# A change to a kernel

A Trainium2 kernel in Tile for eight cores. Each change is traced through the code before it is run; then its result is given, and at the end why.

## The inputs

From the reference program:

~~~python
kernel_name = 'mk_flamingo_gated_d1_seqx_r2_54b98f'
~~~

The reference program's inputs, by name, type and shape, before any split over the cores:

~~~text
x: bfloat16 [32, 256, 512]
ctx_1024: bfloat16 [32, 256, 512]
g_xattn: bfloat16 [1]
g_ffn: bfloat16 [1]
L0_xattn_Wq: bfloat16 [512, 512]
L0_xattn_bq: bfloat16 [512]
L0_xattn_Wk: bfloat16 [512, 512]
L0_xattn_bk: bfloat16 [512]
L0_xattn_Wv: bfloat16 [512, 512]
L0_xattn_bv: bfloat16 [512]
L0_xattn_Wo: bfloat16 [512, 512]
L0_xattn_bo: bfloat16 [512]
L0_ffn_clip_x: bfloat16 [1]
L0_ffn_clip_down: bfloat16 [1]
L0_ffn_w_gate: bfloat16 [1408, 512]
L0_ffn_w_up: bfloat16 [1408, 512]
L0_ffn_w_down: bfloat16 [512, 1408]
~~~

## The kernel

This version passes the check below. Lines that stand in the diff are not repeated here, as marked.

~~~python
from contextlib import ExitStack
import ml_dtypes
import numpy as np
import concourse.bass as bass
from concourse import mybir
from concourse.replica_groups import get_dma_mask_from_physical, logical_to_physical_core_id
F32 = mybir.dt.float32
BF16 = mybir.dt.bfloat16
AF = mybir.ActivationFunctionType
ALU = mybir.AluOpType
AX = mybir.AxisListType
ENG = mybir.EngineType
MAGIC = 12582912.0
GROUPS = [list(range(8))]
ALL = ("core_a", "core_b", "hbm")
WG, WU, WL, WD, SC, SDB, BLOB = 0, 512, 1024, 1408, 2112, 2120, 2248
def input_shard_spec():
    return {
        "x": (ALL, None, None),
        "ctx_1024": (ALL, None, None),
        "L0_ffn_w_gate": (ALL, None),
        "L0_ffn_w_up": (ALL, None),
        "L0_ffn_w_down": (ALL, None),
    }
def _const_table():
    t = np.zeros((128, 128 + 128 + 6), np.float32)
    t[:, :128] = np.eye(128)
    for q in range(96):
        for r in range(8):
            t[q, 128 + r * 16 + q % 16] = 1.0
        t[q, 256 + q // 16] = 1.0
    return t
def kernel(tc, ins, outs):
    nc = tc.nc
    out = outs[0][:, :, :]
    ins = {k: a[tuple(slice(None) for _ in a.shape)] for k, a in ins.items()}
    es = ExitStack()
# ... lines 38 to 100 stand in the diff
    gsrc = cst.tile([128, 4], BF16, name="gsrc")
    for k, n in enumerate(("g_xattn", "g_ffn", "L0_ffn_clip_x", "L0_ffn_clip_down")):
        nc.gpsimd.dma_start(gsrc[:, k : k + 1], ins[n].unsqueeze(0).broadcast_to([128, 1]))
    wg_sb = p1.tile([128, 512], BF16, name="wg_sb")
# ... lines 105 to 194 stand in the diff
        b, et = units[u]
        q0 = b * 256
        s = ps_s.tile([128, 2, 2, 256], F32, name="s")
        for kt in range(2):
            for j in range(2):
                r = 32 * (2 * jp + j)
                nc.tensor.matmul(
                    s[:, j, kt, :],
                    kT[r : r + 32, et, q0 + kt * 128 : q0 + kt * 128 + 128],
                    qT[r : r + 32, et, q0 : q0 + 256],
                    start=True, stop=True, tile_position=(r, 0),
                )
        pt = pp.tile([128, 2, 2, 256], BF16, name="pt", bufs=4)
        nc.scalar.activation(pt[:], s[:], AF.Exp, scale=SCALE)
        pts[u, jp] = pt
# ... lines 210 to 216 stand in the diff
                for j in range(4):
                    h = et * 4 + j
                    lhs = v[:, 2 * b + kt, h * 32 : h * 32 + 32] if part == 0 else ones_b[:]
                    nc.tensor.matmul(
                        o[32 * j : 32 * j + 32, part, :], lhs, pts[u, j // 2][:, j % 2, kt, :],
                        start=kt == 0, stop=kt == 1, tile_position=(0, 32 * j),
                    )
        return o
    def normalise(u, o):
        b, et = units[u]
        rl = pp.tile([128, 256], F32, name="rl", bufs=2)
        rr = pp.tile([128, 256], F32, name="rr", bufs=2)
        nc.scalar.activation(rl[:], o[:, 1, :], AF.Ln)
# ... lines 230 to 236 stand in the diff
        for et in range(4):
            nc.tensor.matmul(
                ps[:], oT[:, et, (t % 2) * 128 : (t % 2) * 128 + 128], wT["Wo"][:, et, :], start=et == 0, stop=et == 3
            )
        nc.vector.scalar_tensor_tensor(x2[:, t, :], ps[:], tgx, x2[:, t, :], ALU.mult, ALU.add)
    def ln2(b):
        mv, rs = layernorm_stats(x2[:, 2 * b : 2 * b + 2], 2, "2")
        y = raw.tile([128, 2, 512], F32, name="y", tag="raw")
        ys[b] = y
        for k, t in enumerate((2 * b, 2 * b + 1)):
            nc.vector.tensor_scalar(y[:, k, :], x2[:, t, :], mv[:, k, 0:1], rs[:, k : k + 1], ALU.subtract, ALU.mult)
            nc.vector.tensor_reduce(ymx[:, t : t + 1], y[:, k, :], AX.X, ALU.max, apply_absolute_value=True)
    units = [(b, et) for et in range(4) for b in range(2)] + [(b, et) for b in (2, 3) for et in range(4)]
    done = set()
    fills = []
    def run(name):
        while name not in done:
            n, f = fills.pop(0)
            f()
            done.add(n)
    def some(k):
        for _ in range(k):
            if fills:
# ... lines 260 to 287 stand in the diff
        nfill = 2 if i < 8 else 1
# ... lines 289 to 311 stand in the diff
        nc.vector.tensor_reduce(mine[:], pt[:], AX.X, ALU.max)
        with tc.collective(replica_groups=GROUPS, shared_outs=[got[:]], sems=1) as cc:
            inc = cc.remote_dma_broadcast_einops(got[:], mine[:], remote_sem=cc.sems[0], repeat="R p f -> S p (R f)")
# ... lines 315 to 368 stand in the diff
    nc.vector.tensor_scalar(sh[:], pb[:], cld, None, ALU.mult)
# ... lines 370 to 390 stand in the diff
    nsem = 8
    with tc.collective(replica_groups=GROUPS, shared_outs=[recv[:]], sems=nsem) as cc:
        for arm in tc.SwitchCoreId([ENG.Pool, ENG.SP], n=128):
            rank = arm.logical % 8
            base = arm.logical - rank
            node = arm.node_id_4
            def phys(r):
                return logical_to_physical_core_id(base + r, node)
            if rank == 0:
                cc.wait_entry_barrier(synchronizes=[recv[:]])
                inc = sum(bin(get_dma_mask_from_physical(phys(r), int(arm))).count("1") for r in range(1, 8))
                for t in range(8):
                    cc.wait_inc(cc.sems[t], inc, acquire=[recv[:, t]])
                    nc.sync.dma_start(ov[t, :, 0, :], obuf[:, t, :])
                    nc.sync.dma_start(ov[t, :, 1:8, :], recv[:, t])
            else:
                me = int(arm)
                dst = phys(0)
                for t in range(8):
                    cc.remote_dma(
# ... lines 411 to 455 stand in the diff
        nc.vector.tensor_copy(blob[:, SDB : SDB + 128].bitcast(F32), pd[:])
        with tc.collective(replica_groups=GROUPS, shared_outs=[every[:]], sems=1) as cc:
            inc = cc.remote_dma_broadcast_einops(every[:], blob[:], remote_sem=cc.sems[0], repeat="R p f -> S p R f")
            cc.wait_inc(cc.sems[0], inc, acquire=[every[:]])
        for g in range(2):
            for c in range(3):
                o = WL + g * 48 + c * 16
                for ht in range(4):
                    nc.gpsimd.tensor_copy(
# ... lines 465 to 470 stand in the diff
        nc.vector.tensor_tensor(
            lm[:], jmask[0:96, :].rearrange("p (r j) -> p r j", r=8), es_f[0:96, :, 2:3].broadcast_to([96, 8, 16]), ALU.mult
        )
# ... lines 474 to 480 stand in the diff
~~~

## The check

Each version is built for the chip and then run in the instruction-level simulator with its race detector on. The run must end, and the outputs must be finite and agree with the reference within bounds. A version can fail by a data race, a semaphore race, a deadlock, NaN or inf, wrong values, a read of memory that it has not written, or a refusal by the build. The simulator fills memory that was never written with NaN and refuses most reads of bytes that still belong to an earlier tile. Tile gives a tile its slot at its first write; tiles of one tag take their slots in the order in which the code first writes them, while other ready work may be reordered; a deadlock over slots is found when the kernel is built.

## Change 1, to the kernel above

~~~diff
--- before.py
+++ after.py
@@ -38,63 +38,67 @@
     with es:
         _body(tc, nc, ins, out, es)
 def _body(tc, nc, ins, out, es):
-    es.enter_context(tc.manual_schedule(engines={ENG.PE, ENG.Activation}))
+    es.enter_context(tc.manual_schedule(engines={ENG.PE, ENG.Activation, ENG.DVE}))
     x_d = ins["x"].rearrange("b s d -> (b s) d")
     c_d = ins["ctx_1024"].rearrange("b s d -> (b s) d")
     es.enter_context(nc.allow_non_contiguous_dma("small bias loads"))
     es.enter_context(nc.allow_low_precision("bf16 matmul operands"))
     cst = es.enter_context(tc.tile_pool(name="cst", bufs=1))
-    nc.scalar.preload_act_table_set("natural_log_exp_and_others")
+    small = es.enter_context(tc.tile_pool(name="small", bufs=2))
+    wk = es.enter_context(tc.tile_pool(name="wk", bufs=2))
+    ps_mm = es.enter_context(tc.tile_pool(name="ps_mm", bufs=2, space=bass.MemoryType.PSUM))
+    ps_s = es.enter_context(tc.tile_pool(name="ps_s", bufs=2, space=bass.MemoryType.PSUM))
+    ps_o = es.enter_context(tc.tile_pool(name="ps_o", bufs=2, space=bass.MemoryType.PSUM))
     ident_b = cst.tile([128, 128], BF16, name="ident_b")
     tab = cst.tile([128, 262], F32, name="tab")
     ident_d = nc.inline_tensor(np.eye(128, dtype=ml_dtypes.bfloat16), name="ident_d")
     tab_d = nc.inline_tensor(_const_table(), name="tab_d")
-    nc.gpsimd.dma_start(ident_b[:], ident_d[:, :])
     ident_f = tab[:, 0:128]
     jmask = tab[:, 128:256]
     gmask = tab[:, 256:262]
     ones_b = cst.tile([128, 32], BF16, name="ones_b")
-    nc.vector.memset(ones_b[:], 1.0)
     ones_row = cst.tile([1, 128], F32, name="ones_row")
-    nc.vector.memset(ones_row[:], 1.0)
     eps_c = cst.tile([128, 1], F32, name="eps_c")
-    nc.vector.memset(eps_c[:], 1e-5)
     magic_c = cst.tile([128, 1], F32, name="magic_c")
-    nc.vector.memset(magic_c[:], MAGIC)
     every = cst.tile([128, 8, BLOB], BF16, name="every")
     wleft = cst.tile([128, 2, 3, 4, 128], BF16, name="wleft")
     x2 = cst.tile([128, 8, 512], F32, name="x2")
     sgs = cst.tile([128, 2, 11], F32, name="sgs")
     gates = cst.tile([128, 4], F32, name="gates")
-    small = es.enter_context(tc.tile_pool(name="small", bufs=2))
+    hbuf = cst.tile([128, 11, 1024], BF16, name="hbuf")
+    hmx = cst.tile([128, 22], F32, name="hmx")
+    ymx = cst.tile([128, 8], F32, name="ymx")
+    qT = cst.tile([128, 4, 1024], BF16, name="qT")
     ph1 = ExitStack()
     p1 = ph1.enter_context(tc.tile_pool(name="p1", bufs=1))
     ld = ph1.enter_context(tc.tile_pool(name="ld", bufs=2))
-    pp = ph1.enter_context(tc.tile_pool(name="pp", bufs=3))
-    ps_mm = ph1.enter_context(tc.tile_pool(name="ps_mm", bufs=2, space=bass.MemoryType.PSUM))
-    ps_s = ph1.enter_context(tc.tile_pool(name="ps_s", bufs=2, space=bass.MemoryType.PSUM))
-    ps_o = ph1.enter_context(tc.tile_pool(name="ps_o", bufs=2, space=bass.MemoryType.PSUM))
+    pp = ph1.enter_context(tc.tile_pool(name="pp", bufs=2))
     raw = ph1.enter_context(tc.tile_pool(name="raw", bufs=4))
     def raw_tile(name):
         return raw.tile([128, 4, 512], BF16, name=name, tag="raw")
     xv = x_d.rearrange("(t p) d -> p t d", p=128)
     x_h = [raw_tile("x0"), raw_tile("x1")]
-    cT = [p1.tile([128, 4, 512], BF16, name=f"cT{h}") for h in range(2)]
+    cT = p1.tile([128, 4, 1024], BF16, name="cT")
+    xT = p1.tile([128, 4, 1024], BF16, name="xT")
     wT = {n: p1.tile([128, 4, 512], BF16, name=f"T_{n}") for n in ("Wk", "Wq", "Wv", "Wo")}
-    def load_w(n):
-        nc.sync.dma_start_transpose(wT[n][:], ins["L0_xattn_" + n])
+    def load_w(n, r0, r1):
+        nc.sync.dma_start_transpose(wT[n][:, :, r0:r1], ins["L0_xattn_" + n][r0:r1, :])
+    def load_c(r0, r1):
+        nc.sync.dma_start_transpose(cT[:, :, r0:r1], c_d[r0:r1, :])
     nc.scalar.dma_start(x_h[0][:, 0:2], xv[:, 0:2])
     nc.scalar.dma_start(x_h[0][:, 2:4], xv[:, 2:4])
-    load_w("Wk")
-    nc.sync.dma_start_transpose(cT[0][:], c_d[0:512, :])
-    load_w("Wq")
-    load_w("Wv")
-    nc.sync.dma_start_transpose(cT[1][:], c_d[512:1024, :])
-    load_w("Wo")
+    nc.gpsimd.dma_start(ident_b[:], ident_d[:, :])
     bias = {}
-    for n in ("bq", "bk"):
+    for n in ("bk", "bq"):
         bias[n] = cst.tile([128, 4], BF16, name=f"sb_{n}")
         nc.gpsimd.dma_start(bias[n][:], ins["L0_xattn_" + n].rearrange("(t p) -> p t", p=128))
+    load_w("Wk", 0, 128)
+    load_c(0, 256)
+    load_w("Wq", 0, 128)
+    load_c(256, 512)
+    load_w("Wv", 0, 512)
+    load_w("Wk", 128, 512)
+    load_w("Wq", 128, 512)
     for n in ("bv", "bo"):
         bias[n] = cst.tile([128, 512], BF16, name=f"sb_{n}")
         nc.gpsimd.dma_start(bias[n][:], ins["L0_xattn_" + n].unsqueeze(0).broadcast_to([128, 512]))
@@ -105,90 +109,94 @@
     wu_sb = p1.tile([128, 512], BF16, name="wu_sb")
     wl_sb = p1.tile([96, 512], BF16, name="wl_sb")
     wd_sb = p1.tile([64, 1408], BF16, name="wd_sb")
-    nc.scalar.dma_start(x_h[1][:], xv[:, 4:8])
+    nc.sync.dma_start(x_h[1][:], xv[:, 4:8])
+    load_c(512, 1024)
     nc.sync.dma_start(wg_sb[:], ins["L0_ffn_w_gate"][0:128, :])
     nc.sync.dma_start(wu_sb[:], ins["L0_ffn_w_up"][0:128, :])
     nc.sync.dma_start(wl_sb[0:48, :], ins["L0_ffn_w_gate"][128:176, :])
     nc.sync.dma_start(wl_sb[48:96, :], ins["L0_ffn_w_up"][128:176, :])
     nc.sync.dma_start(wd_sb[:], ins["L0_ffn_w_down"][:, :])
+    load_w("Wo", 0, 512)
     nc.sync.dma_start(tab[:], tab_d[:, :])
-    gf = small.tile([128, 4], F32, name="gf")
-    nc.scalar.activation(gf[:, 0:2], gsrc[:, 0:2], AF.Exp, scale=2.0)
-    nc.scalar.activation(gf[:, 2:4], gsrc[:, 2:4], AF.Exp, scale=-1.0)
-    nc.vector.tensor_scalar(gf[:], gf[:], 1.0, None, ALU.add)
-    gr = small.tile([128, 4], F32, name="gr")
-    nc.vector.reciprocal(gr[:], gf[:])
-    nc.vector.tensor_scalar(gates[:, 0:2], gr[:, 0:2], -2.0, 1.0, ALU.mult, ALU.add)
-    nc.vector.tensor_scalar(gates[:, 2:4], gr[:, 2:4], 1.0 / 127.0, None, ALU.mult)
+    nc.scalar.preload_act_table_set("natural_log_exp_and_others")
+    nc.vector.memset(eps_c[:], 1e-5)
+    nc.vector.memset(ones_b[:], 1.0)
+    nc.vector.memset(ones_row[:], 1.0)
+    nc.vector.memset(magic_c[:], MAGIC)
+    tgbo = p1.tile([128, 512], F32, name="tgbo")
     tgx, tgf, clx, cld = (gates[:, k : k + 1] for k in range(4))
+    def make_gates():
+        gf = small.tile([128, 4], F32, name="gf")
+        nc.scalar.activation(gf[:, 0:2], gsrc[:, 0:2], AF.Exp, scale=2.0)
+        nc.scalar.activation(gf[:, 2:4], gsrc[:, 2:4], AF.Exp, scale=-1.0)
+        nc.vector.tensor_scalar(gf[:], gf[:], 1.0, None, ALU.add)
+        gr = small.tile([128, 4], F32, name="gr")
+        nc.vector.reciprocal(gr[:], gf[:])
+        nc.vector.tensor_scalar(gates[:, 0:2], gr[:, 0:2], -2.0, 1.0, ALU.mult, ALU.add)
+        nc.vector.tensor_scalar(gates[:, 2:4], gr[:, 2:4], 1.0 / 127.0, None, ALU.mult)
+        nc.gpsimd.tensor_scalar(tgbo[:], bias["bo"][:], tgx, None, ALU.mult)
+        for t in range(8):
+            nc.gpsimd.tensor_tensor(x2[:, t, :], x_h[t // 4][:, t % 4, :], tgbo[:], ALU.add)
     def layernorm_stats(src, nt, tag):
         st = small.tile([128, nt, 6], F32, name="st" + tag)
         mv = small.tile([128, nt, 2], F32, name="mv" + tag)
         for t in range(nt):
             nc.vector.bn_stats(st[:, t, :], src[:, t, :])
+        for t in range(nt):
             nc.vector.bn_aggr(mv[:, t, :], st[:, t, :])
         lnv = small.tile([128, nt], F32, name="lnv" + tag)
         rs = small.tile([128, nt], F32, name="rs" + tag)
         nc.scalar.activation(lnv[:], mv[:, :, 1], AF.Ln, bias=eps_c[:])
         nc.scalar.activation(rs[:], lnv[:], AF.Exp, scale=-0.5)
         return mv, rs
-    trp = ph1.enter_context(tc.tile_pool(name="trp", bufs=2))
-    xT = [None, None]
-    qT = cst.tile([128, 4, 1024], BF16, name="qT")
     kT = p1.tile([128, 4, 1024], BF16, name="kT")
     v = p1.tile([128, 8, 512], BF16, name="v")
-    def transpose_rows(src, dst, ntile, eng):
-        for d2 in range(2):
-            ps = ps_mm.tile([128, 2, 128 * ntile], BF16, name="tp", tag="mm")
-            for k in range(2):
-                for t in range(ntile):
-                    nc.tensor.transpose(
-                        ps[:, k, 128 * t : 128 * t + 128],
-                        src[:, t, (2 * d2 + k) * 128 : (2 * d2 + k) * 128 + 128],
-                        ident_b[:],
-                    )
-            dv = dst[:, 2 * d2 : 2 * d2 + 2, :]
-            if eng == "v":
-                nc.vector.tensor_copy(dv, ps[:])
-            else:
-                nc.scalar.copy(dv, ps[:])
-    def proj_T(wt, src, dst, b, half, et, eng):
-        tok0 = 512 * half
-        ps = ps_mm.tile([128, 512], F32, name="pj", tag="mm")
+    def evac(eng, dst, ps):
+        if eng == "v":
+            nc.vector.tensor_copy(dst, ps)
+        else:
+            nc.scalar.copy(dst, ps)
+    xns = {}
+    def ln1(b):
+        src = x_h[b // 2][:, 2 * (b % 2) : 2 * (b % 2) + 2]
+        mv, rs = layernorm_stats(src, 2, "1")
+        xn = ld.tile([128, 2, 512], BF16, name="xn")
+        for t in range(2):
+            nc.vector.tensor_scalar(
+                xn[:, t, :], src[:, t, :], mv[:, t, 0:1], rs[:, t : t + 1], ALU.subtract, ALU.mult
+            )
+        xns[b] = xn
+    def xtr(b, eng):
+        ps = ps_mm.tile([128, 4, 256], BF16, name="tp", tag="mm")
+        for dt in range(4):
+            for t in range(2):
+                nc.tensor.transpose(
+                    ps[:, dt, 128 * t : 128 * t + 128], xns[b][:, t, dt * 128 : dt * 128 + 128], ident_b[:]
+                )
+        evac(eng, xT[:, :, b * 256 : b * 256 + 256], ps[:])
+    def proj(n, src, dst, b, et, tok0, ntok, eng):
+        ps = ps_mm.tile([128, ntok], F32, name="pj", tag="mm")
         for dt in range(4):
             nc.tensor.matmul(
-                ps[:], wt[:, dt, et * 128 : et * 128 + 128], src[:, dt, :], start=dt == 0, stop=dt == 3,
+                ps[:], wT[n][:, dt, et * 128 : et * 128 + 128], src[:, dt, tok0 : tok0 + ntok],
+                start=dt == 0, stop=dt == 3,
             )
+        dv = dst[:, et, tok0 : tok0 + ntok]
         if eng == "v":
-            nc.vector.tensor_scalar(dst[:, et, tok0 : tok0 + 512], ps[:], b[:, et : et + 1], None, ALU.add)
+            nc.vector.tensor_scalar(dv, ps[:], b[:, et : et + 1], None, ALU.add)
         else:
-            nc.scalar.activation(dst[:, et, tok0 : tok0 + 512], ps[:], AF.Identity, bias=b[:, et : et + 1])
-    def proj_k(half, et, eng="v"):
-        proj_T(wT["Wk"], cT[half], kT, bias["bk"], half, et, eng)
-    def proj_q(half, et, eng="v"):
-        proj_T(wT["Wq"], xT[half], qT, bias["bq"], half, et, eng)
+            nc.scalar.activation(dv, ps[:], AF.Identity, bias=b[:, et : et + 1])
+    def proj_k(et, tok0, ntok=512, eng="v"):
+        proj("Wk", cT, kT, bias["bk"], et, tok0, ntok, eng)
+    def proj_q(et, tok0, ntok=512, eng="v"):
+        proj("Wq", xT, qT, bias["bq"], et, tok0, ntok, eng)
     def proj_v(t):
         ps = ps_mm.tile([128, 512], F32, name="pv", tag="mm")
         for dt in range(4):
             nc.tensor.matmul(
-                ps[:], cT[t // 4][:, dt, (t % 4) * 128 : (t % 4) * 128 + 128], wT["Wv"][:, dt, :],
-                start=dt == 0, stop=dt == 3,
+                ps[:], cT[:, dt, t * 128 : t * 128 + 128], wT["Wv"][:, dt, :], start=dt == 0, stop=dt == 3,
             )
         nc.vector.tensor_tensor(v[:, t, :], ps[:], bias["bv"][:], ALU.add)
-    def ln1(half, eng):
-        t0 = 4 * half
-        mv, rs = layernorm_stats(x_h[half], 4, "1")
-        xn = ld.tile([128, 4, 512], BF16, name="xn")
-        for t in range(4):
-            nc.vector.tensor_scalar(
-                xn[:, t, :], x_h[half][:, t, :], mv[:, t, 0:1], rs[:, t : t + 1], ALU.subtract, ALU.mult
-            )
-        xT[half] = trp.tile([128, 4, 512], BF16, name="xT", tag="T")
-        return lambda: transpose_rows(xn[:, 0:4], xT[half], 4, eng)
-    tgbo = p1.tile([128, 512], F32, name="tgbo")
-    nc.vector.tensor_scalar(tgbo[:], bias["bo"][:], tgx, None, ALU.mult)
-    for t in range(8):
-        nc.gpsimd.tensor_tensor(x2[:, t, :], x_h[t // 4][:, t % 4, :], tgbo[:], ALU.add)
     SCALE = 1.0 / float(np.sqrt(32.0))
     pts, oTs = {}, {}
     def scores(u, jp):
@@ -210,7 +218,7 @@
     def weighted(u):
         b, et = units[u]
         if et == 0:
-            oTs[b] = pp.tile([128, 4, 256], BF16, name="oT", bufs=3)
+            oTs[b] = pp.tile([128, 4, 256], BF16, name="oT", bufs=2)
         o = ps_o.tile([128, 2, 256], F32, name="o")
         for part in range(2):
             for kt in range(2):
@@ -230,7 +238,6 @@
         nc.scalar.activation(rr[:], rl[:], AF.Exp, scale=-1.0)
         nc.vector.tensor_tensor(oTs[b][:, et, :], o[:, 0, :], rr[:], ALU.mult)
     ys = [None] * 4
-    ymx = cst.tile([128, 8], F32, name="ymx")
     def wo(t):
         ps = ps_mm.tile([128, 512], F32, name="po", tag="mm")
         oT = oTs[t // 2]
@@ -260,28 +267,33 @@
                 run(fills[0][0])
     def add(name, f, *a):
         fills.append((name, lambda: f(*a)))
-    add("x0", ln1(0, "s"))
-    add("k00", proj_k, 0, 0, "s")
-    add("q00", proj_q, 0, 0, "v")
+    ln1(0)
+    xtr(0, "s")
+    proj_k(0, 0, 256, "s")
+    proj_q(0, 0, 256, "v")
+    ln1(1)
+    scores(0, 0)
+    scores(0, 1)
+    xtr(1, "v")
+    proj_k(0, 256, 256)
+    proj_q(0, 256, 256)
+    make_gates()
+    fw, scales = ffn_weights(tc, nc, ps_mm, p1, small, wk, every, wleft, sgs, wg_sb, wu_sb, wl_sb, wd_sb,
+                     ident_f, jmask, gmask)
     for t in range(4):
         add(f"v{t}", proj_v, t)
     for et in range(1, 4):
-        add(f"k0{et}", proj_k, 0, et)
-        add(f"q0{et}", proj_q, 0, et)
-    run("q00")
-    add("x1", ln1(1, "v"))
+        add(f"k0{et}", proj_k, et, 0)
+        add(f"q0{et}", proj_q, et, 0)
+        if et < 3:
+            add(f"ln1{et}", ln1, et + 1)
+            add(f"xtr{et}", xtr, et + 1, "v")
     for et in range(4):
-        add(f"k1{et}", proj_k, 1, et)
-        add(f"q1{et}", proj_q, 1, et)
+        add(f"k1{et}", proj_k, et, 512)
+        add(f"q1{et}", proj_q, et, 512)
         if et == 0:
             for t in range(4, 8):
                 add(f"v{t}", proj_v, t)
-    fw = ffn_weights(tc, nc, ps_mm, p1, small, cst, every, wleft, sgs, wg_sb, wu_sb, wl_sb, wd_sb,
-                     ident_b, ident_f, jmask, gmask)
-    for k, f in enumerate(fw):
-        add(f"fw{k}", f)
-    scores(0, 0)
-    scores(0, 1)
     nu = len(units)
     for i in range(nu):
         b, et = units[i]
@@ -289,23 +301,34 @@
         some(nfill)
         if i + 1 < nu:
             b1, e1 = units[i + 1]
-            run(f"q{b1 // 2}{e1}")
+            if i:
+                run(f"q{b1 // 2}{e1}" if e1 or b1 > 1 else "v1")
             scores(i + 1, 0)
             some(nfill - 1)
             scores(i + 1, 1)
         run(f"v{2 * b + 1}")
+        if i >= 4 and fw:
+            fw.pop(0)()
         o = weighted(i)
         normalise(i, o)
-        if et == 3:
-            for t in (2 * b, 2 * b + 1):
+        if i >= 2 and units[i - 2][1] == 3:
+            bb = units[i - 2][0]
+            for t in (2 * bb, 2 * bb + 1):
                 fills.insert(t % 2, (f"wo{t}", lambda t=t: wo(t)))
-            fills.insert(2, (f"ln{b}", lambda b=b: ln2(b)))
+            fills.insert(2, (f"ln{bb}", lambda bb=bb: ln2(bb)))
+    while fw:
+        fw.pop(0)()
     while fills:
         some(1)
-    def allreduce_max(cols, ps_pool, tag):
+    wo(6)
+    wo(7)
+    ln2(3)
+    nc.scalar.preload_act_table_set("silu_and_others")
+    scales()
+    def allreduce_max(cols, tag):
         m = small.tile([128, 1], F32, name="m" + tag)
         nc.vector.tensor_reduce(m[:], cols, AX.X, ALU.max)
-        pt = ps_pool.tile([1, 128], F32, name="mt" + tag, tag="mm")
+        pt = ps_mm.tile([1, 128], F32, name="mt" + tag, tag="mm")
         nc.tensor.transpose(pt[:], m[:], ident_f)
         mine = cst.tile([1, 1], F32, name="mine" + tag)
         got = cst.tile([1, 8], F32, name="got" + tag)
@@ -315,54 +338,68 @@
             cc.wait_inc(cc.sems[0], inc, acquire=[got[:]])
         g = small.tile([1, 1], F32, name="g" + tag)
         nc.vector.tensor_reduce(g[:], got[:], AX.X, ALU.max)
-        pb = ps_pool.tile([128, 1], F32, name="pb" + tag, tag="mm")
+        pb = ps_mm.tile([128, 1], F32, name="pb" + tag, tag="mm")
         nc.tensor.matmul(pb[:], ones_row[:], g[:], start=True, stop=True)
         return pb
-    pb = allreduce_max(ymx[:], ps_mm, "x")
+    pb = allreduce_max(ymx[:], "x")
     sx = cst.tile([128, 1], F32, name="sx")
     ix = cst.tile([128, 1], F32, name="ix")
     nc.vector.tensor_scalar(sx[:], pb[:], clx, None, ALU.mult)
     nc.vector.reciprocal(ix[:], sx[:])
     nc.vector.tensor_scalar(sgs[:], sgs[:], sx[:], None, ALU.mult)
-    xqT = [qT[:, :, 0:512], qT[:, :, 512:1024]]
-    nc.scalar.preload_act_table_set("silu_and_others")
-    for half in range(2):
-        xq = ld.tile([128, 4, 512], BF16, name="xq", tag="xn")
-        for k in range(4):
-            t = 4 * half + k
-            ta = pp.tile([128, 512], F32, name="ta", bufs=2)
-            tb = pp.tile([128, 512], BF16, name="tb", bufs=2)
+    xqT = qT
+    xq_ps = {}
+    def quant_x(t):
+        ta = wk.tile([128, 512], F32, name="ta", tag="f", bufs=3)
+        xq = wk.tile([128, 512], BF16, name="xq")
+        if t % 2 == 0:
             nc.scalar.activation(ta[:], ys[t // 2][:, t % 2, :], AF.Identity, bias=magic_c[:], scale=ix[:])
-            nc.vector.tensor_scalar(tb[:], ta[:], MAGIC, 127.0, ALU.subtract, ALU.min)
-            nc.vector.tensor_scalar(xq[:, k, :], tb[:], -128.0, None, ALU.max)
-        transpose_rows(xq[:, 0:4], xqT[half], 4, "v")
+        else:
+            nc.gpsimd.tensor_scalar(ta[:], ys[t // 2][:, t % 2, :], ix[:], MAGIC, ALU.mult, ALU.add)
+        nc.vector.tensor_scalar(xq[:], ta[:], MAGIC, 127.0, ALU.subtract, ALU.min)
+        nc.vector.tensor_scalar(xq[:], xq[:], -128.0, None, ALU.max)
+        ps = ps_mm.tile([128, 4, 128], BF16, name="xqp", tag="mm")
+        for ht in range(4):
+            nc.tensor.transpose(ps[:, ht, :], xq[:, ht * 128 : ht * 128 + 128], ident_b[:])
+        xq_ps[t] = ps
+    def quant_x_evac(t):
+        evac("v" if t % 2 == 0 else "s", xqT[:, :, t * 128 : t * 128 + 128], xq_ps[t][:])
+    def gate_up(nt, c):
+        ps = ps_s.tile([128, 2, 512], F32, name="s")
+        for g in range(2):
+            for ht in range(4):
+                if c < 8:
+                    lhs = every[:, c, g * 512 + ht * 128 : g * 512 + ht * 128 + 128]
+                else:
+                    lhs = wleft[:, g, c - 8, ht, :]
+                nc.tensor.matmul(
+                    ps[:, g, :], lhs, xqT[:, ht, nt * 512 : nt * 512 + 512], start=ht == 0, stop=ht == 3
+                )
+        sil = wk.tile([128, 512], F32, name="sil", tag="f", bufs=3)
+        nc.scalar.activation(sil[:], ps[:, 0, :], AF.Silu, scale=sgs[:, 0, c : c + 1])
+        hv = hbuf[:, c, nt * 512 : nt * 512 + 512]
+        nc.vector.scalar_tensor_tensor(hv, ps[:, 1, :], sgs[:, 1, c : c + 1], sil[:], ALU.mult, ALU.mult)
+        k = nt * 11 + c
+        nc.vector.tensor_reduce(hmx[:, k : k + 1], hv, AX.X, ALU.max, apply_absolute_value=True)
+    for t in range(4):
+        quant_x(t)
+        if t:
+            quant_x_evac(t - 1)
+    quant_x_evac(3)
+    for c in range(11):
+        gate_up(0, c)
+        if c in (1, 3, 5, 7):
+            quant_x(4 + c // 2)
+        if c in (2, 4, 6, 8):
+            quant_x_evac(3 + c // 2)
+    for c in range(11):
+        gate_up(1, c)
     ph1.close()
-    ph2 = ExitStack()
-    p2 = ph2.enter_context(tc.tile_pool(name="p2", bufs=1))
-    sp = ph2.enter_context(tc.tile_pool(name="sp", bufs=3))
-    hbuf = p2.tile([128, 11, 1024], BF16, name="hbuf")
-    hmx = p2.tile([128, 22], F32, name="hmx")
-    ps_f = ph2.enter_context(tc.tile_pool(name="ps_f", bufs=3, space=bass.MemoryType.PSUM))
-    ps_d = ph2.enter_context(tc.tile_pool(name="ps_d", bufs=2, space=bass.MemoryType.PSUM))
-    for nt in range(2):
-        for c in range(11):
-            ps = []
-            for g in range(2):
-                p = ps_f.tile([128, 512], F32, name=f"gu{g}")
-                for ht in range(4):
-                    if c < 8:
-                        lhs = every[:, c, g * 512 + ht * 128 : g * 512 + ht * 128 + 128]
-                    else:
-                        lhs = wleft[:, g, c - 8, ht, :]
-                    nc.tensor.matmul(p[:], lhs, xqT[nt][:, ht, :], start=ht == 0, stop=ht == 3)
-                ps.append(p)
-            sil = sp.tile([128, 512], F32, name="sil")
-            nc.scalar.activation(sil[:], ps[0][:], AF.Silu, scale=sgs[:, 0, c : c + 1])
-            hv = hbuf[:, c, nt * 512 : nt * 512 + 512]
-            nc.vector.scalar_tensor_tensor(hv, ps[1][:], sgs[:, 1, c : c + 1], sil[:], ALU.mult, ALU.mult)
-            k = nt * 11 + c
-            nc.vector.tensor_reduce(hmx[:, k : k + 1], hv, AX.X, ALU.max, apply_absolute_value=True)
-    pb = allreduce_max(hmx[:], ps_d, "h")
+    p2 = es.enter_context(tc.tile_pool(name="p2", bufs=1))
+    sp = es.enter_context(tc.tile_pool(name="sp", bufs=2))
+    recv = p2.tile([128, 8, 7, 512], BF16, name="recv")
+    obuf = p2.tile([128, 8, 512], BF16, name="obuf")
+    pb = allreduce_max(hmx[:], "h")
     sh = cst.tile([128, 1], F32, name="sh")
     ih = cst.tile([128, 1], F32, name="ih")
     fs = cst.tile([128, 1], F32, name="fs")
@@ -370,21 +407,28 @@
     nc.vector.reciprocal(ih[:], sh[:])
     nc.vector.tensor_scalar(fs[:], sh[:], tgf, None, ALU.mult)
     sdb = every[:, :, SDB : SDB + 128].bitcast(F32)
-    obuf = p2.tile([128, 8, 512], BF16, name="obuf")
-    recv = p2.tile([128, 8, 7, 512], BF16, name="recv")
+    hqs = {}
+    def quant_h(t):
+        ha = sp.tile([128, 11, 128], F32, name="ha")
+        hb = sp.tile([128, 11, 128], BF16, name="hb")
+        hq = sp.tile([128, 11, 128], BF16, name="hq")
+        for c0, c1 in ((0, 4), (4, 11)) if t == 0 else ((0, 11),):
+            nc.scalar.activation(
+                ha[:, c0:c1], hbuf[:, c0:c1, t * 128 : t * 128 + 128], AF.Identity, bias=magic_c[:], scale=ih[:]
+            )
+            nc.vector.tensor_scalar(hb[:, c0:c1], ha[:, c0:c1], MAGIC, 127.0, ALU.subtract, ALU.min)
+            nc.vector.tensor_scalar(hq[:, c0:c1], hb[:, c0:c1], -128.0, None, ALU.max)
+        hqs[t] = hq
+    quant_h(0)
     for t in range(8):
-        ha = sp.tile([128, 11, 128], F32, name="ha", bufs=2)
-        hb = sp.tile([128, 11, 128], BF16, name="hb", bufs=2)
-        hq = sp.tile([128, 11, 128], BF16, name="hq", bufs=2)
-        nc.scalar.activation(ha[:], hbuf[:, :, t * 128 : t * 128 + 128], AF.Identity, bias=magic_c[:], scale=ih[:])
-        nc.vector.tensor_scalar(hb[:], ha[:], MAGIC, 127.0, ALU.subtract, ALU.min)
-        nc.vector.tensor_scalar(hq[:], hb[:], -128.0, None, ALU.max)
-        ps = ps_d.tile([128, 8, 64], F32, name="dn", tag="mm")
+        if t + 1 < 8:
+            quant_h(t + 1)
+        ps = ps_o.tile([128, 8, 64], F32, name="o")
         for c in range(11):
             nc.tensor.matmul(
-                ps[:], hq[:, c, :], every[:, :, WD + c * 64 : WD + c * 64 + 64], start=c == 0, stop=c == 10
+                ps[:], hqs[t][:, c, :], every[:, :, WD + c * 64 : WD + c * 64 + 64], start=c == 0, stop=c == 10
             )
-        tt = sp.tile([128, 8, 64], F32, name="tt", bufs=2)
+        tt = sp.tile([128, 8, 64], F32, name="tt")
         nc.vector.scalar_tensor_tensor(tt[:], ps[:], fs[:], sdb, ALU.mult, ALU.mult)
         nc.vector.tensor_tensor(obuf[:, t, :], tt[:].rearrange("p a b -> p (a b)"), x2[:, t, :], ALU.add)
     ov = out.rearrange("b s d -> (b s) d").rearrange("(r t p) d -> t p r d", t=8, p=128)
@@ -411,45 +455,49 @@
                         recv[:, t, rank - 1, :], obuf[:, t, :], remote_sem=cc.sems[t],
                         pid=dst % 8, routing_id=arm.pa.rid, dma_engine_mask=get_dma_mask_from_physical(me, dst),
                     )
-    ph2.close()
-def ffn_weights(tc, nc, ps_mm, p1, small, cst, every, wleft, sgs, wg_sb, wu_sb, wl_sb, wd_sb,
-                ident_b, ident_f, jmask, gmask):
+def ffn_weights(tc, nc, ps_mm, p1, small, wk, every, wleft, sgs, wg_sb, wu_sb, wl_sb, wd_sb,
+                ident_f, jmask, gmask):
     blob = p1.tile([128, BLOB], BF16, name="blob")
     nc.gpsimd.memset(blob[:, SC : SC + 8], 0.0)
     nc.gpsimd.memset(blob[:, WL:WD], 0.0)
     sc = blob[:, SC : SC + 8].bitcast(F32)
     sd = small.tile([64, 1], F32, name="sd")
-    def part(k, src, n, w):
+    invs = {}
+    def prep(k, src, n, w):
         mx = small.tile([n, 1], F32, name=f"wmx{k}")
         nc.vector.tensor_reduce(mx[:], src[:], AX.X, ALU.max, apply_absolute_value=True)
         s = sc[0:n, k : k + 1] if k < 3 else sd[:]
         nc.vector.tensor_scalar(s, mx[:], 1.0 / 127.0, None, ALU.mult)
         inv = small.tile([n, 1], F32, name=f"winv{k}")
         nc.vector.reciprocal(inv[:], s)
-        wr = p1.tile([n, w], F32, name=f"wr{k}", tag="wr")
         wq = p1.tile([n, w], BF16, name=f"wq{k}", tag="wq")
-        nc.gpsimd.tensor_scalar(wr[:], src[:], inv[:], MAGIC, ALU.mult, ALU.add)
+        wrs = []
+        for q in range(2):
+            wr = wk.tile([n, w // 2], F32, name=f"wr{k}", tag="wr")
+            nc.gpsimd.tensor_scalar(wr[:], src[:, q * (w // 2) : (q + 1) * (w // 2)], inv[:], MAGIC, ALU.mult, ALU.add)
+            wrs.append(wr)
+        invs[k] = (wq, wrs)
+    def finish(k, src, n, w):
+        wq, wrs = invs[k]
+        for q in range(2):
+            wr = wrs[q]
+            if k < 3:
+                nc.vector.tensor_scalar(wq[:, q * 256 : q * 256 + 256], wr[:], MAGIC, None, ALU.subtract)
+            else:
+                wr3 = wr[:].rearrange("p (r i) -> p r i", r=4)
+                nc.vector.tensor_scalar(
+                    wq[:, q * 512 : q * 512 + 512].rearrange("p (r i) -> p r i", r=4),
+                    wr3[:, :, 0:128], MAGIC, None, ALU.subtract,
+                )
+                nc.vector.tensor_scalar(
+                    wq[:, 1024:1408].rearrange("p (c r i) -> p r c i", c=3, r=8)[:, 4 * q : 4 * q + 4],
+                    wr3[:, :, 128:176].rearrange("p r (c i) -> p r c i", c=3), MAGIC, None, ALU.subtract,
+                )
         if k < 3:
-            nc.vector.tensor_scalar(wq[:], wr[:], MAGIC, None, ALU.subtract)
-            ps = ps_mm.tile([128, 4, n], BF16, name="wtp", tag="mm")
-            for ht in range(4):
-                nc.tensor.transpose(ps[:, ht, :], wq[:, ht * 128 : ht * 128 + 128], ident_b[0:n, 0:n])
             o = (WG, WU, WL)[k]
-            nc.vector.tensor_copy(blob[:, o : o + 4 * n].rearrange("p (h i) -> p h i", h=4), ps[:])
+            nc.sync.dma_start_transpose(blob[:, o : o + 4 * n].rearrange("p (h i) -> p h i", h=4), wq[:])
         else:
-            wr3 = wr[:].rearrange("p (r i) -> p r i", r=8)
-            nc.vector.tensor_scalar(
-                wq[:, 0:1024].rearrange("p (r i) -> p r i", r=8), wr3[:, :, 0:128], MAGIC, None, ALU.subtract
-            )
-            for c in range(3):
-                nc.vector.tensor_scalar(
-                    wq[:, 1024 + c * 128 : 1152 + c * 128].rearrange("p (r i) -> p r i", r=8),
-                    wr3[:, :, 128 + 16 * c : 144 + 16 * c], MAGIC, None, ALU.subtract,
-                )
-            ps = ps_mm.tile([128, 11, 64], BF16, name="wdp", tag="mm")
-            for c in range(11):
-                nc.tensor.transpose(ps[:, c, :], wq[:, c * 128 : c * 128 + 128], ident_b[0:64, 0:64])
-            nc.vector.tensor_copy(blob[:, WD : WD + 704], ps[:].rearrange("p c o -> p (c o)"))
+            nc.sync.dma_start_transpose(blob[:, WD : WD + 704].rearrange("p (c o) -> p c o", c=11), wq[:])
     def gather():
         pd = ps_mm.tile([128, 64], F32, name="pd", tag="mm")
         nc.tensor.matmul(pd[:], sd[:].broadcast_to([64, 128]), ident_f[0:64, 0:64], start=True, stop=True)
@@ -465,6 +513,7 @@
                         wleft[:, g, c, ht, :].rearrange("p (r i) -> p r i", r=8),
                         every[:, :, o + ht * 96 : o + ht * 96 + 16],
                     )
+    def scales():
         es_f = every[:, :, SC : SC + 8].bitcast(F32)
         nc.vector.tensor_copy(sgs[:, :, 0:8], es_f[:, :, 0:2].rearrange("p r g -> p g r"))
         lm = small.tile([96, 8, 16], F32, name="lm")
@@ -474,7 +523,9 @@
         pl = ps_mm.tile([128, 6], F32, name="pl", tag="mm")
         nc.tensor.matmul(pl[:], lm[:].rearrange("p r j -> p (r j)"), gmask[0:96, :], start=True, stop=True)
         nc.vector.tensor_copy(sgs[:, :, 8:11], pl[:].rearrange("p (g c) -> p g c", g=2))
+    ws = ((0, wg_sb, 128, 512), (1, wu_sb, 128, 512), (2, wl_sb, 96, 512), (3, wd_sb, 64, 1408))
     thunks = []
-    for k, (src, n, w) in enumerate(((wg_sb, 128, 512), (wu_sb, 128, 512), (wl_sb, 96, 512), (wd_sb, 64, 1408))):
-        thunks.append(lambda k=k, src=src, n=n, w=w: part(k, src, n, w))
-    return [*thunks, gather]
+    for w in ws:
+        thunks.append(lambda w=w: prep(*w))
+        thunks.append(lambda w=w: finish(*w))
+    return [*thunks, gather], scales
~~~

### Trace

1. Hunks in order.
   - Setup: DVE joins `manual_schedule`. Pools `small`, `wk`, `ps_mm`, `ps_s`, `ps_o` move to `es`. `hbuf`, `hmx`, `ymx`, `qT` go to `cst`. `cT` and `xT` become single tiles. Weight and context transposes are cut into ranges.
   - Loads and gates: load order changes and `make_gates` becomes a function. `ln1`/`xtr` go per batch, `proj` takes a token range.
   - `weighted`: `oT` goes from `bufs=3` to `bufs=2`. `ymx` moves.
   - Fill list and main loop: direct calls for the first unit, new fills, `fw` popped from i = 4, `wo`/`ln2` queued two units late.
   - Tail: `wo(6)`, `wo(7)`, `ln2(3)`, `scales()`, `quant_x`, `gate_up` on `ps_s`, late `ph1.close()`, `quant_h`, down projection on `ps_o`.
   - `ffn_weights`: split into `prep`/`finish`, DMA transposes into `blob`, `scales` returned.

2. PSUM. `ps_mm`: 2 tiles of one bank (`tp` is 4*256*2 = 2048 B). `ps_s`: 2*2*256*4 = 4096 B, two banks, times 2 is 4. `ps_o`: 2*256*4 = 2048 B, times 2. The sum is 8 banks, which fits. `gate_up` uses `[128, 2, 512]` F32, also 4096 B, one bank per `g`.

3. SBUF with `ph1` open, in bytes per partition, tiles rounded to 32.
   - `cst`: constants 1952, `every` 35968, `wleft` 6144, `x2` 16384, `sgs` 96, `gates` 32, `hbuf` 22528, `hmx` 96, `ymx` 32, `qT` 8192, biases 2112, `gsrc` 32, reduce and scale tiles 288: 93856.
   - `small`: about 2624.
   - `p1`: `cT`+`xT` 16384, `wT` 16384, FFN sources 5888, `tgbo` 2048, `kT`+`v` 16384, `blob` 4512, `wq` 2816: 64416.
   - `ld` 4096. `pp`: `pt` 8192, `rl`+`rr` 4096, `oT` 4096: 16384. `raw` 16384.
   - `wk`: `f` 6144, `xq` 2048, `wr` 5632: 13824.

   The total is 211584 against about 208 KiB. It fits by about 1,200 B. A third `oT` slot would have been 2048 B more.

4. After `ph1.close()`, 101280 B are freed. `recv` 57344 + `obuf` 8192 + `sp` 2*(5632+2816+2816+2048) = 26624 make 92160. This closes.

5. DMA transposes into `blob`. Offsets in bytes: WU 1024, WL 2048, WD 2816, all multiples of 32. Partition counts 128, 96, 64 are multiples of 16, dtype is BF16, and the destination is SBUF, as the Trainium skill's DMA page requires. They are issued from SP like every other transpose, so there is one transposing stream. No fault here.

6. First unit. `proj_k(0, 0, 256)` reads `wT["Wk"][:, :, 0:128]` and `cT[:, :, 0:256]`, written by `load_w("Wk", 0, 128)` and `load_c(0, 256)`. `xT[:, :, 0:256]` comes from `xtr(0)`. For the second unit, (1, 0), `xtr(1)` and `proj_q(0, 256, 256)` fill the rest. `units[0]`'s `v0`, `v1` are popped in i = 0 before `weighted(0)`. All sources exist.

7. The fill list at the loop's start: v0 v1 v2 v3, k01 q01 ln11 xtr1, k02 q02 ln12 xtr2, k03 q03, k10 q10 v4 v5 v6 v7, k11 q11 k12 q12 k13 q13, 26 entries. For i < 8, `some(nfill)` and `some(nfill - 1)` take three per trip, `run` more if needed.
   - i=0: v0 v1, v2.
   - i=1: v3 k01, `run("q01")`, ln11.
   - i=2: xtr1 k02, q02. i=3: ln12 xtr2, k03. i=4: q03 k10, q10.
   - i=5: v4 v5, v6. i=6: v7 k11, q11. i=7: k12 q12, k13.
   - i=8: `nfill` is 1, so q13; the list is then empty.

   `q10` in i=4 reads `xT` 512:1024, filled by xtr1 and xtr2 in i=2 and i=3. That closes.

8. With `oT` at two slots, who frees the slot for batch 2? Units 0..7 are (0,0),(1,0),(0,1),(1,1),(0,2),(1,2),(0,3),(1,3); unit 8 is (2,0). `oTs[0]` is first written by `normalise(0)` and `oTs[1]` by `normalise(1)`, taking both slots. `oTs[2]` is first written in `normalise(8)`: `nc.vector.tensor_tensor(oTs[b][:, et, :], o[:, 0, :], rr[:], ALU.mult)`. Its slot is that of `oTs[0]`, free once the last reader of `oTs[0]` is through. The readers are the matmuls of `wo(0)` and `wo(1)` (`oT = oTs[t // 2]`).

9. When do `wo(0)` and `wo(1)` come? `if i >= 2 and units[i - 2][1] == 3` is first true at i = 8 (`units[6]` = (0, 3)), and the insertion stands after `normalise(i, o)`. So both are traced after the DVE write that needs them. Can PE still reach them without DVE moving on?
   - End of i=8: fills = [wo0, wo1, ln0].
   - i=9: `some(1)` runs wo0. `run("q12")` does nothing, q12 being done. `scores(10, ...)` follow, `some(0)`, then `weighted(9)`. Then `units[7]` = (1, 3): `fills.insert(t % 2, ...)` puts wo2 at 0, wo3 at 1, and ln1 at 2. Fills = [wo2, wo3, ln1, wo1, ln0].
   - i=10: `some(1)` runs wo2, `scores(11, ...)`, `weighted(10)`.
   - i=11: wo3. i=12: ln1. i=13: wo1.

   On PE, wo1 therefore lies behind `weighted(10)`.

10. Does PE pass `weighted(10)`? `o` has two slots in `ps_o`. `o(9)` takes that of `o(7)`, whose reader `normalise(7)` precedes the blocked write on DVE. `o(10)` needs that of `o(8)`. The last reader of `o(8)` is the very multiply in step 8, which waits for the `oT` slot.
    The cycle: `normalise(8)` on DVE waits for `wo(1)`; `wo(1)` on PE stands behind `weighted(10)`; `weighted(10)` waits for `o(8)` to be freed by `normalise(8)`.

11. Could reordering break it? PE, Activation and now DVE are named in `tc.manual_schedule(engines={ENG.PE, ENG.Activation, ENG.DVE})`, read here as keeping their code order. The `oTs[2]` write and `wo(1)` are on two such engines, so nothing lifts `wo(1)` past `weighted(10)`. `wo0` and `wo2` take the two `mm` slots; `wo3` in i=11 would need `wo0`'s DVE evacuation as well, a second block before wo1. Before the change the third `oT` slot took `oTs[2]` without any release.

12. Remaining places. `raw`'s third `y` needs `x_h[0]` released, whose readers are the `ln1` work and the Pool adds of `make_gates`, all earlier. In `quant_x`, one `xqp` tile is held while the next is written; two `mm` slots suffice. `quant_h(t+1)` before tile t uses two `hq` slots. `gather` is `fw` entry 8, popped at i = 12, after the cycle.

13. The forecast: the operands and space appear legal, so the first failure should be the slot cycle among `oT`, `o` and `wo(1)`, met on every schedule that keeps PE and DVE in code order, and expected at build time. The remaining doubt is how strictly `manual_schedule` keeps that order, plus the space margin of about 1,200 B.

Verdict before the run: it deadlocks (chance of passing: 7 in 100).

### Result

The version deadlocked.

~~~text
concourse.bass_interp.DeadlockException: Deadlock detected!
Tile oT_816 (needed by I-838, InstTensorTensor from kernel.py::239) is waiting for a slot of tag 'oT' (without tag= or offset=, a tile's tag is its name) of pool 'pp' (bufs=2); all of that tag's slots are held by oT_330, oT_398.
Tile o_914 (needed by I-915, InstMatmult from kernel.py::228) is waiting for a slot of tag 'o' (without tag= or offset=, a tile's tag is its name) of pool 'ps_o' (bufs=2); all of that tag's slots are held by o_817, o_862.
If the tiles on a line above must be live at the same time, raise bufs= for their tag or give some of them another tag.
Core 0, ins I-844, InstTensorScalarPtr from kernel.py::248 deadlocked waiting for instruction I-838, InstTensorTensor from kernel.py::239 to start in instruction I-844
Core 0, ins I-859, InstTensorScalarPtr from kernel.py::485 deadlocked waiting for instruction I-844, InstTensorScalarPtr from kernel.py::248 to start in instruction I-859
Core 0, ins I-860, InstTensorScalarPtr from kernel.py::485 deadlocked waiting for instruction I-859, InstTensorScalarPtr from kernel.py::485 to start in instruction I-860
Core 0, ins I-861, InstDmaTransposeAnt from kernel.py::498 deadlocked waiting for instruction I-860, InstTensorScalarPtr from kernel.py::485 to complete in instruction I-861
Core 0, ins I-861, InstDmaTransposeAnt from kernel.py::498 deadlocked waiting for instruction I-859, InstTensorScalarPtr from kernel.py::485 to complete in instruction I-861
Core 0, ins I-883, InstTensorTensor from kernel.py::239 deadlocked waiting for instruction I-860, InstTensorScalarPtr from kernel.py::485 to start in instruction I-883
Core 0, ins I-889, InstTensorScalarPtr from kernel.py::248 deadlocked waiting for instruction I-883, InstTensorTensor from kernel.py::239 to start in instruction I-889
Core 0, ins I-905, InstTensorReduce from kernel.py::468 deadlocked waiting for instruction I-889, InstTensorScalarPtr from kernel.py::248 to start in instruction I-905
[cut]
~~~

## Trying a fix

Steps 8 to 10 found this cycle. `oT_816`, needed by I-838 at line 239, is `oTs[2]` in `normalise(8)`; `o_914`, needed by I-915 at line 228, is `o(10)`, with `o_817` and `o_862` being `o(8)` and `o(9)`. The printed part never names `wo(1)`. First-in-first-out queueing puts it before `weighted(10)` without a third slot.

~~~diff
--- before.py
+++ after.py
@@ -315,6 +315,6 @@
             bb = units[i - 2][0]
             for t in (2 * bb, 2 * bb + 1):
-                fills.insert(t % 2, (f"wo{t}", lambda t=t: wo(t)))
-            fills.insert(2, (f"ln{bb}", lambda bb=bb: ln2(bb)))
+                add(f"wo{t}", wo, t)
+            add(f"ln{bb}", ln2, bb)
     while fw:
         fw.pop(0)()
~~~

The list is empty when `wo0`, `wo1` and `ln0` join it, so `wo1` runs at i = 10, before `weighted(10)`. Its `mm` slot was `q13`'s, evacuated before `normalise(8)`. For `oTs[3]`, written at i = 12, `wo2` runs at i = 12 and `wo3` at i = 13, before `weighted(13)`; `pd` takes `wo1`'s slot and `wo3` takes `wo2`'s. No space is added. The margin of about 1,200 B and faults hidden behind the build's deadlock remain the risk. Chance of passing: 72 in 100.

The patched version passed the check.

The run confirms that, with `wo`, `ln2` queued through `add`, no slot cycle remains and the tiles fit; the patched version was not run on a chip. The patch cures the fault and adds no wait. It gives up the priority of newer entries: `ln1` moves from i = 12 to i = 14, `wo4` from i = 14 to i = 15, and `wo5` falls from i = 15 to the loop `while fills:`, where `ln2(2)` already ran. No other place needs mending.

## Why change 1 failed

A tile waits until every reader of the slot's previous tile is through, and DVE instructions start in code order, as the message's "to start" waits show. Where its own engine is kept in order too, a reader may be queued after the write that needs its slot only if that engine reaches it without passing work that waits for this write, or for anything that stands behind this write on an engine kept in order. The earlier kernel had `bufs=3` for `oT`, so batch 2 needed no release.

On a chip. The build stops while the instructions are being ordered, so no program exists and nothing reaches a chip.

The trace in hindsight. The forecast was right, and steps 8 to 10 decided it. Step 1 misreads part of the setup hunk: `small` was already entered on `es`, `wk` is a new pool, and `ymx` and `qT` were already tiles of `cst`; no later step rests on this. Step 8 follows only the slot of `oTs[0]`; the message lists both slots as held, and the other needs wo3, which step 9 puts at i=11, also behind `weighted(10)`.

Step 11 rested on a reading of `manual_schedule`; the chain of "to start" waits on DVE confirms it for that engine. Step 3's total estimated `small`; the patched version, which leaves the tiles alone, settles that the space suffices.

To carry over. When a tag loses a slot while its last readers are queued later, and the engines are kept in order, list in code order per engine the next first write and those readers, and check that no reader stands behind, or itself needs, work that waits for that blocked write or for what follows it on its engine; here that work was the first write of a PSUM tile.
